# A change to a kernel

A Trainium2 kernel in Tile for eight cores. Each change is traced through the code before it is run; then its result is given, and at the end why.

## The inputs

From the reference program:

~~~python
kernel_name = 'mk_seq_postln_d1_jaxref_r4_2717a1'
~~~

The reference program's inputs, by name, type and shape, before any split over the cores:

~~~text
L0_attn_x: bfloat16 [16, 1024, 256]
L0_attn_Wq: bfloat16 [256, 256]
L0_attn_bq: bfloat16 [256]
L0_attn_Wk: bfloat16 [256, 256]
L0_attn_bk: bfloat16 [256]
L0_attn_Wv: bfloat16 [256, 256]
L0_attn_bv: bfloat16 [256]
L0_attn_Wo: bfloat16 [256, 256]
L0_attn_bo: bfloat16 [256]
L0_ffn_W1: bfloat16 [1024, 256]
L0_ffn_b1: bfloat16 [1024]
L0_ffn_W2: bfloat16 [256, 1024]
L0_ffn_b2: bfloat16 [256]
~~~

## The kernel

This version passes the check below.

~~~python
import math
import numpy as np
import ml_dtypes
import concourse.bass as bass
from concourse import mybir
BF = mybir.dt.bfloat16
F32 = mybir.dt.float32
AF = mybir.ActivationFunctionType
OP = mybir.AluOpType
AX = mybir.AxisListType
PSUM = bass.MemoryType.PSUM
B, S, D, H, HD, DFF = 2, 1024, 256, 16, 16, 1024
EPS_LN = 1e-5
EPS_Q = 1e-5
ALPHA = 1.3
VW = 32
def input_shard_spec():
    return {"L0_attn_x": (("core_a", "core_b", "hbm"), None, None)}
def _tables():
    inv = 1.0 / 10000.0 ** (np.arange(0, HD, 2, dtype=np.float32) / HD)
    fr = np.outer(np.arange(S, dtype=np.float32), inv.astype(np.float32))
    cos, sin = np.cos(fr), np.sin(fr)
    j = (np.arange(128) % HD) // 2
    sign = np.where(np.arange(128) % 2 == 0, -1.0, 1.0)
    ct = cos[:, j].T.astype(np.float32)
    st = (sin[:, j].T * sign[:, None]).astype(np.float32)
    tab = np.stack([ct.reshape(128, 2, 512), st.reshape(128, 2, 512)], axis=2)
    return np.ascontiguousarray(tab.reshape(128, 2048))
def _selectors():
    p = np.arange(128)
    r = p % 32
    sel = np.zeros((128, 8 + 256), np.float32)
    for par in range(2):
        own = (r // 16) == par
        slot = r == (16 if par == 0 else 0)
        sel[:, par * 4 + 0] = own
        sel[:, par * 4 + 1] = slot
        sel[:, par * 4 + 2] = ~slot
        for i in range(128):
            if own[i]:
                sel[i, 8 + par * 128 + (i // 32) * 32 + (16 if par == 0 else 0)] = -ALPHA / 256.0
    return sel
def kernel(tc, ins, outs):
    nc = tc.nc
    x_d = ins["L0_attn_x"]
    out_d = outs[0]
    bf = ml_dtypes.bfloat16
    idm_np = np.zeros((128, 256), np.float32)
    idm_np[:, 0:128] = np.eye(128)
    idm_np[np.arange(128) ^ 1, 128 + np.arange(128)] = 1.0
    idm_d = nc.inline_tensor(idm_np.astype(bf), name="c_idm")
    tab_d = nc.inline_tensor(_tables(), name="c_tab")
    sel_d = nc.inline_tensor(_selectors(), name="c_sel")
    import contextlib
    es = contextlib.ExitStack()
    with es:
        const = es.enter_context(tc.tile_pool(name="const", bufs=1))
        big = es.enter_context(tc.tile_pool(name="big", bufs=1))
        work = es.enter_context(tc.tile_pool(name="work", bufs=2))
        ptp = es.enter_context(tc.tile_pool(name="ptp", bufs=3))
        small = es.enter_context(tc.tile_pool(name="small", bufs=4))
        ps_s = es.enter_context(tc.tile_pool(name="ps_s", bufs=1, space=PSUM))
        ps_o = es.enter_context(tc.tile_pool(name="ps_o", bufs=1, space=PSUM))
        ps_m = es.enter_context(tc.tile_pool(name="ps_m", bufs=2, space=PSUM))
        idm = const.tile([128, 2, 128], BF, name="idm")
        nc.scalar.dma_start(out=idm[:], in_=idm_d[:, :].rearrange("p (r e) -> p r e", r=2))
        ident, swap = idm[:, 0, :], idm[:, 1, :]
        w_nat = {nm: work.tile([128, 2, D], BF, name=f"wn_{nm}", bufs=1) for nm in ("q", "k", "v", "o")}
        def load_w(eng, nm):
            eng.dma_start(out=w_nat[nm][:], in_=ins[f"L0_attn_W{nm}"][:, :].rearrange("(t p) d -> p t d", p=128))
        xs = [[big.tile([128, 4, D], BF, name=f"xs{b}{n}") for n in range(2)] for b in range(B)]
        def load_x(eng, b, n):
            eng.dma_start(out=xs[b][n][:], in_=x_d[b, n * 512:(n + 1) * 512, :].rearrange("(t p) d -> p t d", p=128))
        tab = [const.tile([128, 2, 512], F32, name=f"tab{n}") for n in range(2)]
        bcol = const.tile([128, 3, 2], BF, name="bcol")
        sel = const.tile([128, 8 + 256], F32, name="sel")
        load_w(nc.sync, "k")
        load_x(nc.sync, 0, 0)
        load_w(nc.scalar, "q")
        nc.scalar.dma_start(out=tab[0][:], in_=tab_d[:, 0:1024].rearrange("p (r s) -> p r s", r=2))
        for i, nm in ((0, "q"), (1, "k")):
            nc.gpsimd.dma_start(out=bcol[:, i, :], in_=ins[f"L0_attn_b{nm}"][:].rearrange("(m p) -> p m", p=128))
        load_x(nc.sync, 0, 1)
        nc.sync.dma_start(out=sel[:], in_=sel_d[:, :])
        nc.sync.dma_start(out=tab[1][:], in_=tab_d[:, 1024:2048].rearrange("p (r s) -> p r s", r=2))
        load_w(nc.sync, "v")
        load_w(nc.sync, "o")
        for n in range(2):
            load_x(nc.sync, 1, n)
        w1n = work.tile([128, 8, D], BF, name="w1n", bufs=1)
        nc.sync.dma_start(out=w1n[:], in_=ins["L0_ffn_W1"][:, :].rearrange("(t p) d -> p t d", p=128))
        w2n = work.tile([128, 2, DFF], BF, name="w2n", bufs=1)
        nc.sync.dma_start(out=w2n[:], in_=ins["L0_ffn_W2"][:, :].rearrange("(t p) f -> p t f", p=128))
        warm = const.tile([128, 1], F32, name="warm")
        nc.vector.memset(warm[:], 0.0)
        nc.scalar.activation(out=warm[:], in_=warm[:], func=AF.Exp)
        ones_row = const.tile([1, 128], BF, name="ones_row")
        nc.gpsimd.memset(ones_row[:], 1.0)
        ones_sq = const.tile([128, 128], F32, name="ones_sq")
        nc.gpsimd.memset(ones_sq[:], 1.0)
        mhalf = const.tile([128, 2], F32, name="mhalf")
        nc.gpsimd.memset(mhalf[:], -0.5)
        V, kT, qT, xT = [], [], [], []
        for b in range(B):
            v_ = [big.tile([128, 2, H, VW], BF, name=f"V{b}{t}") for t in range(4)]
            for t in v_:
                nc.gpsimd.memset(t[:, :, :, HD + 1:VW], 0.0)
                nc.gpsimd.memset(t[:, :, :, HD:HD + 1], 1.0)
            V.append(v_)
            kT.append([[big.tile([128, 512], BF, name=f"kT{b}{g}{n}") for n in range(2)] for g in range(4)])
            qT.append([[big.tile([128, 512], BF, name=f"qT{b}{g}{n}") for n in range(2)] for g in range(4)])
            xT.append([big.tile([128, 2, 512], BF, name=f"xT{b}{n}") for n in range(2)])
        nc.gpsimd.dma_start(out=bcol[:, 2, :], in_=ins["L0_attn_bv"][:].rearrange("(m p) -> p m", p=128))
        b1c = const.tile([128, 8], BF, name="b1c")
        nc.gpsimd.dma_start(out=b1c[:], in_=ins["L0_ffn_b1"][:].rearrange("(m p) -> p m", p=128))
        rows = const.tile([1, 2, D], BF, name="rows")
        nc.gpsimd.dma_start(out=rows[:, 0, :], in_=ins["L0_attn_bo"][:].rearrange("(o d) -> o d", o=1))
        nc.gpsimd.dma_start(out=rows[:, 1, :], in_=ins["L0_ffn_b2"][:].rearrange("(o d) -> o d", o=1))
        def msb():
            return ps_m.tile([128, 512], F32, name="ms")
        def msbf(shape):
            return ps_m.tile(shape, BF, name="ms")
        def pro():
            turn[0] ^= 1
            return ps_s.tile([128, 3 - turn[0], 512], F32, name=f"sc{turn[0]}")
        def probf():
            turn[0] ^= 1
            return ps_s.tile([128, 3 - turn[0], 1024], BF, name=f"sc{turn[0]}")
        turn = [1]
        wT = {}
        for nm in ("q", "k"):
            wT[nm] = [const.tile([128, 2, 2, 128], BF, name=f"wT_{nm}{m}") for m in range(2)]
        def prep_qk(nm, m, early=False):
            w = w_nat[nm]
            t = wT[nm][m]
            ps = probf()[:, 0, 0:512] if early else msbf([128, 512])[:]
            for r in range(2):
                for c in range(2):
                    o = (r * 2 + c) * 128
                    nc.tensor.transpose(ps[:, o:o + 128], w[:, m, c * 128:(c + 1) * 128], idm[:, r, :])
            dst = t[:].rearrange("p r c e -> p (r c e)")
            if early:
                nc.scalar.copy(out=dst, in_=ps)
            else:
                nc.vector.tensor_copy(out=dst, in_=ps)
        def prep_plain(nm, eng=None):
            w = w_nat[nm]
            t = const.tile([128, 2, D], BF, name=f"wT_{nm}")
            ps = msbf([128, 2, D])
            for c in range(2):
                for et in range(2):
                    nc.tensor.transpose(ps[:, c, et * 128:(et + 1) * 128], w[:, et, c * 128:(c + 1) * 128], ident)
            if eng is nc.scalar:
                nc.scalar.copy(out=t[:], in_=ps[:])
            else:
                nc.vector.tensor_copy(out=t[:], in_=ps[:])
            wT[nm] = t
        def xt_piece(b, n, early=False):
            ps = probf()[:, 0:2, 0:512] if early else msbf([128, 2, 512])[:]
            for c in range(2):
                for t in range(4):
                    nc.tensor.transpose(ps[:, c, t * 128:(t + 1) * 128], xs[b][n][:, t, c * 128:(c + 1) * 128], ident)
            if early:
                nc.scalar.copy(out=xT[b][n][:, 0, :], in_=ps[:, 0, :])
                nc.vector.tensor_copy(out=xT[b][n][:, 1, :], in_=ps[:, 1, :])
            else:
                nc.vector.tensor_copy(out=xT[b][n][:], in_=ps)
        bias2 = const.tile([128, 2, 2, 2], F32, name="bias2")
        def prep_bias():
            ps = msb()
            for r in range(2):
                nc.tensor.matmul(ps[:, r * 4:r * 4 + 4], idm[:, r, :], bcol[:, 0:2, :].rearrange("p i m -> p (i m)"), start=True, stop=True)
            nc.vector.tensor_copy(out=bias2[:].rearrange("p i r m -> p r i m"), in_=ps[:, 0:8].rearrange("p (r i m) -> p r i m", r=2, i=2))
        bo_bc = const.tile([128, D], F32, name="bo_bc")
        b2_bc = const.tile([128, D], F32, name="b2_bc")
        def prep_rows():
            bvb = const.tile([128, 2, 128], BF, name="bvb")
            for c in range(2):
                nc.gpsimd.tensor_copy(out=bvb[:, c, :], in_=bcol[:, 2, c:c + 1].to_broadcast([128, 128]))
            yield
            ps = msb()
            for c in range(2):
                nc.tensor.matmul(ps[:, 0:D], bvb[:, c, :], wT["o"][:, c, :], start=(c == 0), stop=False)
            nc.tensor.matmul(ps[:, 0:D], ones_row[:], rows[:, 0, :], start=False, stop=True)
            nc.vector.tensor_copy(out=bo_bc[:], in_=ps[:, 0:D])
            yield
            ps = msb()
            nc.tensor.matmul(ps[:, 0:D], ones_row[:], rows[:, 1, :], start=True, stop=True)
            nc.vector.tensor_copy(out=b2_bc[:], in_=ps[:, 0:D])
            yield
        comp = {}
        def proj(b, nm, m, n, early=False):
            i = 0 if nm == "q" else 1
            cp = work.tile([128, 512], BF, name=f"cp_{nm}{m}{n}", bufs=1)
            comp[(b, nm, m, n)] = cp
            ab = []
            big_ps = pro() if early else None
            for r in range(2):
                ps = big_ps[:, r, :] if early else msb()[:]
                for c in range(2):
                    nc.tensor.matmul(ps, wT[nm][m][:, r, c, :], xT[b][n][:, c, :], start=(c == 0), stop=(c == 1))
                t = work.tile([128, 512], F32, name=f"rope{r}")
                nc.vector.scalar_tensor_tensor(out=t[:], in0=ps, scalar=bias2[:, i, r, m:m + 1], in1=tab[n][:, r, :], op0=OP.add, op1=OP.mult)
                ab.append(t)
                if r == 0:
                    yield
            eng = nc.vector if early else nc.gpsimd
            eng.tensor_tensor(out=cp[:], in0=ab[0][:], in1=ab[1][:], op=OP.add)
            yield
        def k_split(b, m, par, n):
            nc.vector.tensor_scalar(out=kT[b][m * 2 + par][n][:], in0=comp[(b, "k", m, n)][:], scalar1=sel[:, par * 4:par * 4 + 1], scalar2=sel[:, par * 4 + 1:par * 4 + 2], op0=OP.mult, op1=OP.add)
        wsel = {}
        def wsel_piece(b, m):
            ks = small.tile([128, 1], F32, name="ks")
            nc.vector.tensor_reduce(out=ks[:], in_=comp[(b, "k", m, 0)][:, 0:256], axis=AX.X, op=OP.add, apply_absolute_value=True)
            w = work.tile([128, 2, 128], BF, name=f"wsel{m}", bufs=1)
            nc.vector.tensor_scalar(out=w[:].rearrange("p a e -> p (a e)"), in0=sel[:, 8:264], scalar1=ks[:], scalar2=None, op0=OP.mult)
            wsel[(b, m)] = w
        absq = {}
        def abs_piece(b, m, n):
            aq = work.tile([128, 512], BF, name=f"aq{m}", bufs=1)
            cq = comp[(b, "q", m, n)]
            nc.vector.scalar_tensor_tensor(out=aq[:], in0=cq[:], scalar=-1.0, in1=cq[:], op0=OP.mult, op1=OP.max)
            absq[(b, m, n)] = aq
        def q_split(b, m, par, n, early=False):
            ps = pro()[:, 0, :] if early else msb()[:]
            nc.tensor.matmul(ps, wsel[(b, m)][:, par, :], absq[(b, m, n)][:], start=True, stop=True)
            nc.vector.scalar_tensor_tensor(out=qT[b][m * 2 + par][n][:], in0=comp[(b, "q", m, n)][:], scalar=sel[:, par * 4 + 2:par * 4 + 3], in1=ps, op0=OP.mult, op1=OP.add)
        def v_piece(b, t2):
            ps = msb()
            for u in range(2):
                t = t2 * 2 + u
                for c in range(2):
                    nc.tensor.matmul(ps[:, u * D:(u + 1) * D], xT[b][t // 4][:, c, (t % 4) * 128:(t % 4 + 1) * 128], wT["v"][:, c, :], start=(c == 0), stop=(c == 1))
            nc.vector.tensor_copy(out=V[b][t2][:, :, :, 0:HD], in_=ps[:].rearrange("p (u h d) -> p u h d", u=2, d=HD))
        w1T = const.tile([128, 2, DFF], BF, name="w1T")
        w2T = const.tile([128, 8, D], BF, name="w2T")
        qw = {}
        def quant(src, n, nm):
            s = small.tile([128, 2], F32, name="gs")
            flat = src[:].rearrange("p a b -> p (a b)")
            for hf in range(2):
                nc.vector.tensor_reduce(out=s[:, hf:hf + 1], in_=flat[:, hf * 1024:(hf + 1) * 1024], axis=AX.X, op=OP.add, apply_absolute_value=True)
                yield
            ps = msb()
            nc.tensor.matmul(ps[:, 0:2], ones_sq[:], s[:], start=True, stop=True)
            th = const.tile([128, 4], F32, name=f"th_{nm}")
            nc.vector.tensor_reduce(out=th[:, 2:3], in_=ps[:, 0:2], axis=AX.X, op=OP.add)
            nc.vector.tensor_scalar(out=th[:, 0:1], in0=th[:, 2:3], scalar1=0.5 / n, scalar2=0.5 * EPS_Q, op0=OP.mult, op1=OP.add)
            nc.vector.tensor_scalar(out=th[:, 1:2], in0=th[:, 0:1], scalar1=-1.0, scalar2=None, op0=OP.mult)
            yield
            neg = work.tile([128, 2048], BF, name="qneg", bufs=1)
            q = work.tile(list(src.shape), BF, name=f"qw_{nm}", bufs=1)
            qf = q[:].rearrange("p a b -> p (a b)")
            nc.vector.tensor_scalar(out=neg[:], in0=flat, scalar1=th[:, 1:2], scalar2=None, op0=OP.is_lt)
            yield
            nc.vector.tensor_scalar(out=qf, in0=flat, scalar1=th[:, 0:1], scalar2=None, op0=OP.is_gt)
            yield
            nc.gpsimd.tensor_tensor(out=qf, in0=qf, in1=neg[:], op=OP.subtract)
            yield
            qw[nm] = q
        def late_prep():
            prep_plain("o")
            yield
            yield from prep_rows()
            yield from quant(w1n, 1024.0 * 256.0, "w1")
            yield from quant(w2n, 1024.0 * 256.0, "w2")
            for c in range(2):
                ps = msbf([128, DFF])
                for t in range(8):
                    nc.tensor.transpose(ps[:, t * 128:(t + 1) * 128], qw["w1"][:, t, c * 128:(c + 1) * 128], ident)
                nc.vector.tensor_copy(out=w1T[:, c, :], in_=ps[:])
                yield
            for hf in range(2):
                ps = msbf([128, 4, D])
                for f in range(4):
                    for dt_ in range(2):
                        ft = hf * 4 + f
                        nc.tensor.transpose(ps[:, f, dt_ * 128:(dt_ + 1) * 128], qw["w2"][:, dt_, ft * 128:(ft + 1) * 128], ident)
                nc.vector.tensor_copy(out=w2T[:, hf * 4:(hf + 1) * 4, :], in_=ps[:])
                yield
        units = [(b, qc, g, kt, j) for b in range(B) for qc in range(2) for g in range(4) for kt in range(8) for j in range(4)]
        steps = []
        while sum(map(len, steps)) < len(units):
            at = sum(map(len, steps))
            steps.append(units[at:at + (2 if len(steps) % 2 else 3)])
        nsteps = len(steps)
        per = nsteps // 4
        rden = const.tile([128, 16, 16], F32, name="rden")
        o_t, pts, acc = {}, {}, {}
        def scores(i):
            us = steps[i]
            W = 3 - i % 2
            ps = ps_s.tile([128, W, 512], F32, name=f"sc{i % 2}")
            for a, (b, qc, g, kt, j) in enumerate(us):
                r = slice(32 * j, 32 * j + 32)
                nc.tensor.matmul(ps[:, a, :], kT[b][g][kt // 4][r, (kt % 4) * 128:(kt % 4 + 1) * 128], qT[b][g][qc][r, :], start=True, stop=True)
            pt = ptp.tile([128, W, 512], BF, name=f"pt{i % 2}")
            nc.scalar.activation(out=pt[:, 0:len(us), :], in_=ps[:, 0:len(us), :], func=AF.Exp, scale=0.25)
            for a, u in enumerate(us):
                pts[u] = pt[:, a, :]
        def pv(u):
            b, qc, g, kt, j = u
            pt = pts.pop(u)
            first = kt == 0 and j == 0
            if first:
                acc[(b, qc, g)] = (ps_o.tile([128, 4, 4, VW], F32, name="acc"), [])
            a, st = acc[(b, qc, g)]
            h = (g // 2) * 8 + 2 * j + g % 2
            for qt in range(4):
                is_st = first and qt == 0
                ins_ = nc.tensor.matmul(
                    a[:, qt, j, :], pt[:, qt * 128:(qt + 1) * 128], V[b][kt // 2][:, kt % 2, h, :],
                    start=is_st, stop=(kt == 7 and j == 3 and qt == 3), skip_group_check=True)
                if is_st:
                    st.append(ins_)
                elif kt == 0:
                    tc.add_manual_dep(ins_.ins, st[0].ins.name, mybir.DependencyInfo(mybir.DependencyClass.NoSync, mybir.DependencyReason.DATA), reason="bank start")
            if kt == 7 and j == 3:
                if g == 0:
                    o_t[(b, qc)] = work.tile([128, 4, D], BF, name="o_t")
                o = o_t[(b, qc)]
                r = rden[:, (b * 2 + qc) * 4 + g, :].rearrange("p (a c) -> p a c", a=4)
                nc.vector.reciprocal(out=r, in_=a[:, :, :, HD])
                ov = o[:].rearrange("p q (m j e d) -> p q m j e d", m=2, j=4, e=2)[:, :, g // 2, :, g % 2, :]
                nc.vector.tensor_tensor(out=ov, in0=a[:, :, :, 0:HD], in1=r.unsqueeze(3).to_broadcast([128, 4, 4, HD]), op=OP.mult)
        def rstd_of(mv):
            r = small.tile([128, 2], F32, name="rstd")
            nc.gpsimd.tensor_scalar(out=r[:], in0=mv[:, :, 1], scalar1=EPS_LN, scalar2=None, op0=OP.add)
            nc.gpsimd.tensor_tensor(out=r[:], in0=r[:], in1=mhalf[:], op=OP.pow)
            return r
        def tail(b, qc):
            o = o_t[(b, qc)]
            x_ = xs[b][qc]
            xb = work.tile([128, 4, D], F32, name="xb", bufs=1)
            for qt in range(4):
                nc.gpsimd.tensor_tensor(out=xb[:, qt, :], in0=x_[:, qt, :], in1=bo_bc[:], op=OP.add)
            ps = msbf([128, 2, 512])
            for qt in range(4):
                for c in range(2):
                    nc.tensor.transpose(ps[:, c, qt * 128:(qt + 1) * 128], o[:, qt, c * 128:(c + 1) * 128], ident)
            oT = work.tile([128, 2, 512], BF, name="oT")
            nc.vector.tensor_copy(out=oT[:], in_=ps[:])
            yield
            x1 = work.tile([128, 4, D], BF, name="x1")
            xr = work.tile([128, 4, D], F32, name="xb", bufs=1)
            pend = []
            def norm(pair, t, mv, r, dst):
                for u in range(2):
                    nc.vector.tensor_scalar(out=dst[:, pair * 2 + u, :], in0=t[:, u, :], scalar1=mv[:, u, 0:1], scalar2=r[:, u:u + 1], op0=OP.subtract, op1=OP.mult)
            def stats(ps, res, pair):
                t = work.tile([128, 2, D], F32, name="t1")
                nc.vector.tensor_tensor(out=t[:], in0=ps[:].rearrange("p (u d) -> p u d", u=2), in1=res[:, pair * 2:pair * 2 + 2, :], op=OP.add)
                mv = small.tile([128, 2, 2], F32, name="mv")
                for u in range(2):
                    bs = small.tile([128, 6], F32, name="bs")
                    nc.vector.bn_stats(out=bs[:], in_=t[:, u, :])
                    nc.vector.bn_aggr(out=mv[:, u, :], in_=bs[:])
                return t, mv, rstd_of(mv)
            for pair in range(2):
                ps = msb()
                for u in range(2):
                    qt = pair * 2 + u
                    for c in range(2):
                        nc.tensor.matmul(ps[:, u * D:(u + 1) * D], oT[:, c, qt * 128:(qt + 1) * 128], wT["o"][:, c, :], start=(c == 0), stop=(c == 1))
                pend.append((pair,) + stats(ps, xb, pair))
                yield
            for pair in range(2):
                pr_, t, mv, r = pend[pair]
                norm(pair, t, mv, r, x1)
                for u in range(2):
                    qt = pair * 2 + u
                    nc.gpsimd.tensor_tensor(out=xr[:, qt, :], in0=x1[:, qt, :], in1=b2_bc[:], op=OP.add)
                yield
            ps = msbf([128, 2, 512])
            for qt in range(4):
                for c in range(2):
                    nc.tensor.transpose(ps[:, c, qt * 128:(qt + 1) * 128], x1[:, qt, c * 128:(c + 1) * 128], ident)
            x1T = work.tile([128, 2, 512], BF, name="x1T")
            nc.vector.tensor_copy(out=x1T[:], in_=ps[:])
            yield
            hT = work.tile([128, 8, 512], BF, name="hT", bufs=1)
            for f in range(8):
                ps = msb()
                for c in range(2):
                    nc.tensor.matmul(ps[:], w1T[:, c, f * 128:(f + 1) * 128], x1T[:, c, :], start=(c == 0), stop=(c == 1))
                nc.vector.tensor_scalar(out=hT[:, f, :], in0=ps[:], scalar1=b1c[:, f:f + 1], scalar2=0.0, op0=OP.add, op1=OP.max)
                yield
            ob = work.tile([128, 4, D], BF, name="ob")
            pend = []
            for pair in range(2):
                ps = msb()
                n = 0
                for u in range(2):
                    qt = pair * 2 + u
                    for f in range(8):
                        nc.tensor.matmul(ps[:, u * D:(u + 1) * D], hT[:, f, qt * 128:(qt + 1) * 128], w2T[:, f, :], start=(f == 0), stop=(f == 7))
                        n += 1
                        if n % 4 == 0 and n < 16:
                            yield
                pend.append((pair,) + stats(ps, xr, pair))
                yield
            for pair in range(2):
                pr_, t, mv, r = pend[pair]
                norm(pair, t, mv, r, ob)
            send(b, qc, ob)
            yield
        outv = out_d[:, :, :].rearrange("(r b) (c t p) d -> b c p r t d", b=2, c=2, p=128)
        def send(b, qc, ob):
            ev = work.tile([128, 8, 4, D], BF, name="ev", bufs=1)
            with tc.collective(replica_groups=[list(range(8))], shared_outs=[ev[:]], sems=1) as cc:
                (recv,) = cc.sems
                cc.remote_dma_broadcast_einops(ev[:].rearrange("p r t d -> p r (t d)"), ob[:].rearrange("p t d -> p (t d)"), remote_sem=recv, repeat="R p f -> S p R f")
                cc.wait_inc(recv, 16, acquire=[ev[:]])
            for r in range(8):
                (nc.sync if r % 2 else nc.scalar if (b, qc) == (1, 1) else nc.sync).dma_start(out=outv[b, qc][:, r], in_=ev[:, r, :, :])
        def drain(gen):
            for _ in gen:
                pass
        es.enter_context(tc.manual_schedule(engines={mybir.EngineType.PE, mybir.EngineType.Activation, mybir.EngineType.DVE}))
        prep_qk("k", 0, early=True)
        prep_bias()
        prep_qk("q", 0, early=True)
        xt_piece(0, 0, early=True)
        drain(proj(0, "k", 0, 0, early=True))
        drain(proj(0, "q", 0, 0, early=True))
        k_split(0, 0, 0, 0)
        wsel_piece(0, 0)
        abs_piece(0, 0, 0)
        q_split(0, 0, 0, 0, early=True)
        xt_piece(0, 1, early=True)
        prep_plain("v", nc.scalar)
        drain(proj(0, "k", 0, 1, early=True))
        k_split(0, 0, 0, 1)
        v_piece(0, 0)
        def rest0():
            b = 0
            v_piece(b, 1)
            yield
            k_split(b, 0, 1, 0)
            k_split(b, 0, 1, 1)
            v_piece(b, 2)
            yield
            q_split(b, 0, 1, 0)
            yield
            v_piece(b, 3)
            yield
            prep_qk("k", 1)
            yield
            yield from proj(b, "k", 1, 0)
            prep_qk("q", 1)
            wsel_piece(b, 1)
            yield
            yield from proj(b, "q", 1, 0)
            abs_piece(b, 1, 0)
            yield from proj(b, "k", 1, 1)
            q_split(b, 1, 0, 0)
            for n in range(2):
                k_split(b, 1, 0, n)
            yield
            q_split(b, 1, 1, 0)
            for n in range(2):
                k_split(b, 1, 1, n)
            yield
            for m in range(2):
                yield from proj(b, "q", m, 1)
                abs_piece(b, m, 1)
                for par in range(2):
                    q_split(b, m, par, 1)
                    yield
        def batch(b):
            for n in range(2):
                xt_piece(b, n)
                yield
            for m in range(2):
                yield from proj(b, "k", m, 0)
                wsel_piece(b, m)
                yield from proj(b, "k", m, 1)
                for n in range(2):
                    yield from proj(b, "q", m, n)
                    abs_piece(b, m, n)
                    k_split(b, m, 0, n)
                    k_split(b, m, 1, n)
                    for par in range(2):
                        q_split(b, m, par, n)
                        yield
                    if m == 0:
                        for t2 in range(2):
                            v_piece(b, n * 2 + t2)
                            yield
        fills = [(0, lambda: rest0()), (0, lambda: late_prep()), (0, lambda: batch(1)),
                 (per + 2, lambda: tail(0, 0)), (2 * per + 2, lambda: tail(0, 1)), (3 * per + 2, lambda: tail(1, 0))]
        cur = [None]
        def fill(i):
            while True:
                if cur[0] is None:
                    if not fills or fills[0][0] > i:
                        return
                    cur[0] = fills.pop(0)[1]()
                try:
                    next(cur[0])
                    return
                except StopIteration:
                    cur[0] = None
        held = []
        scores(0)
        for i in range(nsteps):
            if i + 1 < nsteps:
                scores(i + 1)
            if i > 0:
                us = held + steps[i - 1]
                held = []
                for n, u in enumerate(us):
                    if u[3] == 0 and u[4] == 0 and n > 0:
                        held = us[n:]
                        break
                    pv(u)
            fill(i)
        for u in held + steps[-1]:
            pv(u)
        print("LEFT", len(fills), cur[0] is not None)
        while cur[0] is not None or fills:
            fill(10 ** 6)
        drain(tail(1, 1))
~~~

## The check

Each version is built for the chip and then run in the instruction-level simulator with its race detector on. The run must end, and the outputs must be finite and agree with the reference within bounds. A version can fail by a data race, a semaphore race, a deadlock, NaN or inf, wrong values, a read of memory that it has not written, or a refusal by the build. The simulator fills memory that was never written with NaN and refuses most reads of bytes that still belong to an earlier tile. Tile gives a tile its slot at its first write; tiles of one tag take their slots in the order in which the code first writes them, while other ready work may be reordered; a deadlock over slots is found when the kernel is built.

## Change 1, to the kernel above

~~~diff
--- before.py
+++ after.py
@@ -91,6 +91,8 @@
         nc.sync.dma_start(out=w1n[:], in_=ins["L0_ffn_W1"][:, :].rearrange("(t p) d -> p t d", p=128))
         w2n = work.tile([128, 2, DFF], BF, name="w2n", bufs=1)
         nc.sync.dma_start(out=w2n[:], in_=ins["L0_ffn_W2"][:, :].rearrange("(t p) f -> p t f", p=128))
+        zeros = work.tile([128, 512], BF, name="rope0")
+        nc.vector.memset(zeros[:], 0.0)
         warm = const.tile([128, 1], F32, name="warm")
         nc.vector.memset(warm[:], 0.0)
         nc.scalar.activation(out=warm[:], in_=warm[:], func=AF.Exp)
@@ -127,6 +129,10 @@
             turn[0] ^= 1
             return ps_s.tile([128, 3 - turn[0], 1024], BF, name=f"sc{turn[0]}")
         turn = [1]
+        def heat(n):
+            ps = ps_o.tile([128, 512], F32, name="acc")
+            for _ in range(n):
+                nc.tensor.matmul(ps[:], zeros[:, 0:128], zeros[:], start=True, stop=True)
         wT = {}
         for nm in ("q", "k"):
             wT[nm] = [const.tile([128, 2, 2, 128], BF, name=f"wT_{nm}{m}") for m in range(2)]
@@ -177,36 +183,36 @@
             bvb = const.tile([128, 2, 128], BF, name="bvb")
             for c in range(2):
                 nc.gpsimd.tensor_copy(out=bvb[:, c, :], in_=bcol[:, 2, c:c + 1].to_broadcast([128, 128]))
-            yield
+            yield 2
             ps = msb()
             for c in range(2):
                 nc.tensor.matmul(ps[:, 0:D], bvb[:, c, :], wT["o"][:, c, :], start=(c == 0), stop=False)
             nc.tensor.matmul(ps[:, 0:D], ones_row[:], rows[:, 0, :], start=False, stop=True)
             nc.vector.tensor_copy(out=bo_bc[:], in_=ps[:, 0:D])
-            yield
+            yield 1
             ps = msb()
             nc.tensor.matmul(ps[:, 0:D], ones_row[:], rows[:, 1, :], start=True, stop=True)
             nc.vector.tensor_copy(out=b2_bc[:], in_=ps[:, 0:D])
-            yield
+            yield 1
         comp = {}
         def proj(b, nm, m, n, early=False):
             i = 0 if nm == "q" else 1
             cp = work.tile([128, 512], BF, name=f"cp_{nm}{m}{n}", bufs=1)
             comp[(b, nm, m, n)] = cp
             ab = []
-            big_ps = pro() if early else None
+            big_ps = pro() if early is True else None
             for r in range(2):
-                ps = big_ps[:, r, :] if early else msb()[:]
+                ps = big_ps[:, r, :] if early is True else msb()[:]
                 for c in range(2):
                     nc.tensor.matmul(ps, wT[nm][m][:, r, c, :], xT[b][n][:, c, :], start=(c == 0), stop=(c == 1))
                 t = work.tile([128, 512], F32, name=f"rope{r}")
                 nc.vector.scalar_tensor_tensor(out=t[:], in0=ps, scalar=bias2[:, i, r, m:m + 1], in1=tab[n][:, r, :], op0=OP.add, op1=OP.mult)
                 ab.append(t)
                 if r == 0:
-                    yield
+                    yield 1
             eng = nc.vector if early else nc.gpsimd
             eng.tensor_tensor(out=cp[:], in0=ab[0][:], in1=ab[1][:], op=OP.add)
-            yield
+            yield 1
         def k_split(b, m, par, n):
             nc.vector.tensor_scalar(out=kT[b][m * 2 + par][n][:], in0=comp[(b, "k", m, n)][:], scalar1=sel[:, par * 4:par * 4 + 1], scalar2=sel[:, par * 4 + 1:par * 4 + 2], op0=OP.mult, op1=OP.add)
         wsel = {}
@@ -218,7 +224,7 @@
             wsel[(b, m)] = w
         absq = {}
         def abs_piece(b, m, n):
-            aq = work.tile([128, 512], BF, name=f"aq{m}", bufs=1)
+            aq = work.tile([128, 512], BF, name=f"aq{m}{n}", bufs=1)
             cq = comp[(b, "q", m, n)]
             nc.vector.scalar_tensor_tensor(out=aq[:], in0=cq[:], scalar=-1.0, in1=cq[:], op0=OP.mult, op1=OP.max)
             absq[(b, m, n)] = aq
@@ -241,27 +247,27 @@
             flat = src[:].rearrange("p a b -> p (a b)")
             for hf in range(2):
                 nc.vector.tensor_reduce(out=s[:, hf:hf + 1], in_=flat[:, hf * 1024:(hf + 1) * 1024], axis=AX.X, op=OP.add, apply_absolute_value=True)
-                yield
+                yield 1
             ps = msb()
             nc.tensor.matmul(ps[:, 0:2], ones_sq[:], s[:], start=True, stop=True)
             th = const.tile([128, 4], F32, name=f"th_{nm}")
             nc.vector.tensor_reduce(out=th[:, 2:3], in_=ps[:, 0:2], axis=AX.X, op=OP.add)
             nc.vector.tensor_scalar(out=th[:, 0:1], in0=th[:, 2:3], scalar1=0.5 / n, scalar2=0.5 * EPS_Q, op0=OP.mult, op1=OP.add)
             nc.vector.tensor_scalar(out=th[:, 1:2], in0=th[:, 0:1], scalar1=-1.0, scalar2=None, op0=OP.mult)
-            yield
+            yield 1
             neg = work.tile([128, 2048], BF, name="qneg", bufs=1)
             q = work.tile(list(src.shape), BF, name=f"qw_{nm}", bufs=1)
             qf = q[:].rearrange("p a b -> p (a b)")
             nc.vector.tensor_scalar(out=neg[:], in0=flat, scalar1=th[:, 1:2], scalar2=None, op0=OP.is_lt)
-            yield
+            yield 1
             nc.vector.tensor_scalar(out=qf, in0=flat, scalar1=th[:, 0:1], scalar2=None, op0=OP.is_gt)
-            yield
+            yield 1
             nc.gpsimd.tensor_tensor(out=qf, in0=qf, in1=neg[:], op=OP.subtract)
-            yield
+            yield 1
             qw[nm] = q
         def late_prep():
             prep_plain("o")
-            yield
+            yield 1
             yield from prep_rows()
             yield from quant(w1n, 1024.0 * 256.0, "w1")
             yield from quant(w2n, 1024.0 * 256.0, "w2")
@@ -270,7 +276,7 @@
                 for t in range(8):
                     nc.tensor.transpose(ps[:, t * 128:(t + 1) * 128], qw["w1"][:, t, c * 128:(c + 1) * 128], ident)
                 nc.vector.tensor_copy(out=w1T[:, c, :], in_=ps[:])
-                yield
+                yield 1
             for hf in range(2):
                 ps = msbf([128, 4, D])
                 for f in range(4):
@@ -278,7 +284,7 @@
                         ft = hf * 4 + f
                         nc.tensor.transpose(ps[:, f, dt_ * 128:(dt_ + 1) * 128], qw["w2"][:, dt_, ft * 128:(ft + 1) * 128], ident)
                 nc.vector.tensor_copy(out=w2T[:, hf * 4:(hf + 1) * 4, :], in_=ps[:])
-                yield
+                yield 1
         units = [(b, qc, g, kt, j) for b in range(B) for qc in range(2) for g in range(4) for kt in range(8) for j in range(4)]
         steps = []
         while sum(map(len, steps)) < len(units):
@@ -341,7 +347,7 @@
                     nc.tensor.transpose(ps[:, c, qt * 128:(qt + 1) * 128], o[:, qt, c * 128:(c + 1) * 128], ident)
             oT = work.tile([128, 2, 512], BF, name="oT")
             nc.vector.tensor_copy(out=oT[:], in_=ps[:])
-            yield
+            yield 2
             x1 = work.tile([128, 4, D], BF, name="x1")
             xr = work.tile([128, 4, D], F32, name="xb", bufs=1)
             pend = []
@@ -364,28 +370,28 @@
                     for c in range(2):
                         nc.tensor.matmul(ps[:, u * D:(u + 1) * D], oT[:, c, qt * 128:(qt + 1) * 128], wT["o"][:, c, :], start=(c == 0), stop=(c == 1))
                 pend.append((pair,) + stats(ps, xb, pair))
-                yield
+                yield 1 + pair
             for pair in range(2):
                 pr_, t, mv, r = pend[pair]
                 norm(pair, t, mv, r, x1)
                 for u in range(2):
                     qt = pair * 2 + u
                     nc.gpsimd.tensor_tensor(out=xr[:, qt, :], in0=x1[:, qt, :], in1=b2_bc[:], op=OP.add)
-                yield
+                yield 1 + pair
             ps = msbf([128, 2, 512])
             for qt in range(4):
                 for c in range(2):
                     nc.tensor.transpose(ps[:, c, qt * 128:(qt + 1) * 128], x1[:, qt, c * 128:(c + 1) * 128], ident)
             x1T = work.tile([128, 2, 512], BF, name="x1T")
             nc.vector.tensor_copy(out=x1T[:], in_=ps[:])
-            yield
+            yield 2
             hT = work.tile([128, 8, 512], BF, name="hT", bufs=1)
             for f in range(8):
                 ps = msb()
                 for c in range(2):
                     nc.tensor.matmul(ps[:], w1T[:, c, f * 128:(f + 1) * 128], x1T[:, c, :], start=(c == 0), stop=(c == 1))
                 nc.vector.tensor_scalar(out=hT[:, f, :], in0=ps[:], scalar1=b1c[:, f:f + 1], scalar2=0.0, op0=OP.add, op1=OP.max)
-                yield
+                yield 1 + f // 7
             ob = work.tile([128, 4, D], BF, name="ob")
             pend = []
             for pair in range(2):
@@ -397,14 +403,14 @@
                         nc.tensor.matmul(ps[:, u * D:(u + 1) * D], hT[:, f, qt * 128:(qt + 1) * 128], w2T[:, f, :], start=(f == 0), stop=(f == 7))
                         n += 1
                         if n % 4 == 0 and n < 16:
-                            yield
+                            yield 1
                 pend.append((pair,) + stats(ps, xr, pair))
-                yield
+                yield 1 + pair
             for pair in range(2):
                 pr_, t, mv, r = pend[pair]
                 norm(pair, t, mv, r, ob)
             send(b, qc, ob)
-            yield
+            yield 1
         outv = out_d[:, :, :].rearrange("(r b) (c t p) d -> b c p r t d", b=2, c=2, p=128)
         def send(b, qc, ob):
             ev = work.tile([128, 8, 4, D], BF, name="ev", bufs=1)
@@ -418,90 +424,114 @@
             for _ in gen:
                 pass
         es.enter_context(tc.manual_schedule(engines={mybir.EngineType.PE, mybir.EngineType.Activation, mybir.EngineType.DVE}))
+        heat(10)
         prep_qk("k", 0, early=True)
+        prep_qk("q", 0, early=True)
+        heat(3)
+        xt_piece(0, 0, early=True)
         prep_bias()
-        prep_qk("q", 0, early=True)
-        xt_piece(0, 0, early=True)
         drain(proj(0, "k", 0, 0, early=True))
         drain(proj(0, "q", 0, 0, early=True))
         k_split(0, 0, 0, 0)
         wsel_piece(0, 0)
         abs_piece(0, 0, 0)
         q_split(0, 0, 0, 0, early=True)
-        xt_piece(0, 1, early=True)
-        prep_plain("v", nc.scalar)
-        drain(proj(0, "k", 0, 1, early=True))
-        k_split(0, 0, 0, 1)
-        v_piece(0, 0)
         def rest0():
             b = 0
+            prep_plain("v", nc.vector)
+            xt_piece(b, 1)
+            yield 0
+            v_piece(b, 0)
+            yield 1
+            yield from proj(b, "k", 0, 1, early=2)
             v_piece(b, 1)
-            yield
+            yield 1
+            k_split(b, 0, 0, 1)
+            v_piece(b, 2)
+            yield 1
+            q_split(b, 0, 1, 0)
             k_split(b, 0, 1, 0)
             k_split(b, 0, 1, 1)
-            v_piece(b, 2)
-            yield
-            q_split(b, 0, 1, 0)
-            yield
+            yield 1
             v_piece(b, 3)
-            yield
+            yield 1
             prep_qk("k", 1)
-            yield
+            yield 1
+            prep_qk("q", 1)
+            yield 1
             yield from proj(b, "k", 1, 0)
-            prep_qk("q", 1)
+            yield from proj(b, "q", 1, 0)
             wsel_piece(b, 1)
-            yield
-            yield from proj(b, "q", 1, 0)
+            yield from proj(b, "k", 1, 1)
             abs_piece(b, 1, 0)
-            yield from proj(b, "k", 1, 1)
+            k_split(b, 1, 0, 0)
+            k_split(b, 1, 1, 0)
+            yield 2
             q_split(b, 1, 0, 0)
-            for n in range(2):
-                k_split(b, 1, 0, n)
-            yield
+            yield 1
             q_split(b, 1, 1, 0)
-            for n in range(2):
-                k_split(b, 1, 1, n)
-            yield
-            for m in range(2):
-                yield from proj(b, "q", m, 1)
-                abs_piece(b, m, 1)
-                for par in range(2):
-                    q_split(b, m, par, 1)
-                    yield
+            k_split(b, 1, 0, 1)
+            k_split(b, 1, 1, 1)
+            yield 1
+            yield from proj(b, "q", 0, 1)
+            yield from proj(b, "q", 1, 1)
+            abs_piece(b, 0, 1)
+            yield 1
+            q_split(b, 0, 0, 1)
+            abs_piece(b, 1, 1)
+            yield 1
+            q_split(b, 0, 1, 1)
+            yield 1
+            q_split(b, 1, 0, 1)
+            yield 1
+            q_split(b, 1, 1, 1)
+            yield 1
         def batch(b):
             for n in range(2):
                 xt_piece(b, n)
-                yield
+                yield 2
             for m in range(2):
                 yield from proj(b, "k", m, 0)
+                yield from proj(b, "k", m, 1)
                 wsel_piece(b, m)
-                yield from proj(b, "k", m, 1)
+                yield from proj(b, "q", m, 0)
+                k_split(b, m, 0, 0)
+                k_split(b, m, 1, 0)
+                yield from proj(b, "q", m, 1)
+                k_split(b, m, 0, 1)
+                k_split(b, m, 1, 1)
+                abs_piece(b, m, 0)
+                if m == 0:
+                    for t2 in range(2):
+                        v_piece(b, t2)
+                        yield 1
+                abs_piece(b, m, 1)
+                if m == 0:
+                    for t2 in range(2):
+                        v_piece(b, t2 + 2)
+                        yield 1
+                else:
+                    yield 2
                 for n in range(2):
-                    yield from proj(b, "q", m, n)
-                    abs_piece(b, m, n)
-                    k_split(b, m, 0, n)
-                    k_split(b, m, 1, n)
                     for par in range(2):
                         q_split(b, m, par, n)
-                        yield
-                    if m == 0:
-                        for t2 in range(2):
-                            v_piece(b, n * 2 + t2)
-                            yield
-        fills = [(0, lambda: rest0()), (0, lambda: late_prep()), (0, lambda: batch(1)),
-                 (per + 2, lambda: tail(0, 0)), (2 * per + 2, lambda: tail(0, 1)), (3 * per + 2, lambda: tail(1, 0))]
-        cur = [None]
+                        yield 1
+        todo = [(0, rest0), (0, late_prep), (0, lambda: batch(1)),
+                (per + 2, lambda: tail(0, 0)), (2 * per + 2, lambda: tail(0, 1)), (3 * per + 2, lambda: tail(1, 0))]
+        active = []
         def fill(i):
-            while True:
-                if cur[0] is None:
-                    if not fills or fills[0][0] > i:
-                        return
-                    cur[0] = fills.pop(0)[1]()
+            while len(active) < 2 and todo and todo[0][0] <= i:
+                active.append([todo.pop(0)[1](), 0])
+            for ent in list(active):
+                if ent[1] > i:
+                    continue
                 try:
-                    next(cur[0])
+                    ent[1] = i + next(ent[0])
+                    if ent[1] == i:
+                        ent[1] = i + next(ent[0])
                     return
                 except StopIteration:
-                    cur[0] = None
+                    active.remove(ent)
         held = []
         scores(0)
         for i in range(nsteps):
@@ -518,7 +548,8 @@
             fill(i)
         for u in held + steps[-1]:
             pv(u)
-        print("LEFT", len(fills), cur[0] is not None)
-        while cur[0] is not None or fills:
-            fill(10 ** 6)
+        i = nsteps
+        while todo or active:
+            fill(i)
+            i += 1
         drain(tail(1, 1))
~~~

### Trace

**Step 1. Hunks in order.**
- `zeros`: a BF [128,512] tile in `work` under tag `rope0` (bufs=2), memset on VectorE.
- `heat(n)`: a `ps_o` tile of tag `acc` (bufs=1), n matmuls of zeros.
- `prep_rows`, `proj`, `quant`, `late_prep`, `tail`: yields carry delays. `proj` tests `early is True`, so 2 selects `ms` PSUM with a VectorE add.
- `aq{m}` becomes `aq{m}{n}`: four tags instead of two.
- Preamble: heats added, `prep_bias` moved after `xt_piece(0,0)`. `xt_piece(0,1)`, `prep_plain("v")`, `proj k 0 1`, `k_split(0,0,0,1)` and `v_piece(0,0)` move into `rest0`.
- `rest0` and `batch` reordered.
- `fill`: two active generators with due times.
- The final loop advances `i`.

**Step 2. `zeros` and `heat`.** Does a slot stay held? `zeros` takes one `rope0` slot of 2048 bytes (the F32 size). Its last reader is `heat(3)`, before any `proj` on PE. The first `proj` takes the other slot and the second reuses the slot of `zeros` after that read. `heat(10)`, `heat(3)` and then `pv` write `acc` in that order. [128,512] F32 and [128,4,4,32] F32 are both 2 KiB, one bank. The heats are never read, so each release depends only on earlier PE work. All heat values are 0 and every matmul has `start=True`. The first `pv` matmul also has `start=True`, which the Trainium skill's PSUM page says clears the bank's written-bits for the quadrants it writes; all 128 partitions are written. The moving operand has 512 columns, which is legal.

**Step 3. Preamble PSUM.** `turn` starts at 1. `prep_qk k` takes sc0 (3 banks), `prep_qk q` sc1, `xt_piece` sc0 with `[:, 0:2, 0:512]`, `proj k` sc1 with r = 0,1 of 2, `proj q` sc0, `q_split` sc1. Then `scores(0)` takes sc0 after `proj q` is read, and `scores(1)` takes sc1 after `q_split` is read. Every reader is emitted earlier. `bias2` is written by `prep_bias`, before its first read in `proj`. Banks remain 5+1+2 = 8.

**Step 4. Does `rest0` write each tile before its reader is emitted?** Steps hold 3,2,3,2 units, so step 2k starts at unit 5k. `scores(i+1)` and `pv(steps[i-1])` precede `fill(i)`.
- fill(0): `prep_plain v`, `xt_piece(0,1)`, `yield 0`; `ent[1] == i` triggers a second `next`, which runs `v_piece(0,0)`. `pv` of unit 0 comes at i=1: in time.
- fill(1), fill(2): `proj k 0 1`. fill(3): `v_piece(0,1)`; unit 8 is in step 3, pv at i=4: in time.
- fill(4): `k_split(0,0,0,1)`. Unit 16 (kt=4) is in step 6 = units 15,16,17, whose scores are emitted at i=5 before fill(5). One fill of margin, sufficient. `v_piece(0,2)` is also here, needed at i=7.
- fill(5): kT and qT of g=1; unit 32 is in step 12, emitted at i=11.
- fill(6): V[0][3]; unit 24 is in step 9, pv at i=10.
- fill(7)–(8) `prep_qk` m=1; (9)–(12) k10 and q10; (13)–(14) `wsel_piece` and k11; (15) abs and n=0 splits, yield 2.
- fill(17): qT[0][2][0]; unit 64 is in step 25, scores at i=24. fill(18): qT[0][3][0] and the n=1 splits; unit 96 is in step 38.
- fill(19)–(22) q01 and q11, (23) abs, (24)–(27) the four qc=1 tiles; unit 128 is in step 51, emitted at i=50.

**Step 5. Late prep and batch.** `late_prep` gets fill(16) for `prep_plain("o")`. At fill(28) `rest0` stops and `late_prep` writes `bvb`, yielding 2. At fill(29) `batch` joins and does `xt_piece(1,0)`. `late_prep` then holds 30–47 (bo, b2, six slices per quant, four transposes). At 48 it stops and `batch` does `xt_piece(1,1)`, yielding 2. From 50: projections to 57, V pieces 58–61, q splits 62–65; m=1 projections 66–73, 74 with yield 2, q splits 76–79. The first b=1 unit, 256, is in step 102, emitted at i=101. All kT, qT and V of b=1 exist by then. The bufs=1 tags `cp_*`, `aq*` and `wsel*` are rewritten only after `rest0` ended, so no b=0 reader follows. Two `proj` generators are never active together.

**Step 6. Can two tails deadlock?** `xb` has bufs=1 (shared with `xr`) and `t1` has bufs=2, held from `stats` to `norm`. An interleaved second tail could wait in VectorE order on a read emitted later. There are 204 full steps covering 510 units plus one of 2, so nsteps=205 and per=51; thresholds are 53, 104, 155.
- tail(0,0): first slice at 75, stats 80 and 81, norms 83 and 84, `x1T` 86, hT 88–95, second matmul from 97, stats at 100 and 104, then due 106.
- tail(0,1) joins at 104, but tail(0,0) comes first in `active` and takes that fill. At 105 tail(0,1) runs its first slice: `xb` writes and `oT`. The last reads of tail(0,0)'s `xr` were emitted at 104, so the slot is freed by earlier work.
- 106: tail(0,0) norms and sends, freeing both `t1`. 107: it stops, and tail(0,1) runs its first `stats`.

The overlap is exactly one slice, which touches neither `t1` nor `hT`. tail(0,1) ends at 134. tail(1,0) runs 155–184. Then `todo` and `active` are empty at 205, and `drain(tail(1,1))` runs alone.

**Step 7. Do the tails have inputs?** Unit 127 is pv'd at i=51, unit 255 (step 102) at i=103, unit 383 (step 153) at i=154; each precedes its tail. The third `o_t` is allocated near i=115, after the first was read at 75. `ms` tiles held across yields in the second matmul never coexist with another tail's.

**Step 8. SBUF bytes.** const 29,696; big 65,536; work 99,328 with four `aq`; ptp 15,360; small 640. The total is 210,560. The skill's SBUF page gives about 208 KiB usable. The remainder is about 2,300 bytes, tight but inside.

**Step 9. Operands.** `early=2` adds two SBUF tiles on VectorE from partition 0. `prep_plain` with `nc.vector` falls to the `tensor_copy` branch. GpSimd gets no PSUM operand. The removed early blocks had no explicit waits, and all semaphores there are generated.

**Step 10. Weighing.** No fault was found. The riskiest new access is the scores read of `kT[0][0][1]` in step 6, closed by `k_split(b, 0, 0, 1)` at fill(4), before i=5. The next is the `xb` overlap at 105, closed by `stats(ps, xr, pair)` at 104. Residual risk lies in the thin SBUF margin and in slot behaviour not printed. The forecast is a pass.

Verdict before the run: it passes the check (chance of passing: 86 in 100).

### Result

The version passed the check.

## Why change 1 passed

A near version deadlocked:

~~~text
concourse.bass_interp.DeadlockException: Deadlock detected!
Tile aq0_1606 (needed by I-1607, InstTensorScalarPtr from kernel.py::229) is waiting for a slot of tag 'aq0' (without tag= or offset=, a tile's tag is its name) of pool 'work' (bufs=1); all of that tag's slots are held by aq0_1561.
Tile ms_1651 (needed by I-1652, InstMatmult from kernel.py::233) is waiting for a slot of tag 'ms' (without tag= or offset=, a tile's tag is its name) of pool 'ps_m' (bufs=2); all of that tag's slots are held by ms_1608, ms_1632.
If the tiles on a line above must be live at the same time, raise bufs= for their tag or give some of them another tag.
[cut]
~~~

From that version to this one:

~~~diff
--- before.py
+++ after.py
@@ -225,5 +225,5 @@
         absq = {}
         def abs_piece(b, m, n):
-            aq = work.tile([128, 512], BF, name=f"aq{m}", bufs=1)
+            aq = work.tile([128, 512], BF, name=f"aq{m}{n}", bufs=1)
             cq = comp[(b, "q", m, n)]
             nc.vector.scalar_tensor_tensor(out=aq[:], in0=cq[:], scalar=-1.0, in1=cq[:], op0=OP.mult, op1=OP.max)
~~~

The easiest place to break is the q part of `batch`. Within one m, `abs_piece(b, m, 0)` and `abs_piece(b, m, 1)` are now both issued before the first `q_split(b, m, par, n)`, which reads n=0. Both tiles must therefore be live at once. `name=f"aq{m}{n}"` gives each its own tag and slot, so the second write waits for no later read.

The near version differs only in `name=f"aq{m}"` with `bufs=1`. Its message has `aq0_1606`, needed by an InstTensorScalarPtr in `abs_piece`, waiting for the slot held by `aq0_1561`. These are likely n=1 and n=0 of m=0 in `batch(1)`.

VectorE order is fixed by `manual_schedule`, so the copies of the two following `v_piece` calls stand behind that blocked write. `ms_1608` and `ms_1632` are likely their PSUM tiles, filling both `ms` slots. `ms_1651`, for the `q_split` matmul that would read the first `aq0`, then gets none, which closes the cycle.

The rule, from the check's text and the message: a tile takes its slot at its first write, and a tag's slots bound how many of its tiles live together. In `rest0` each m's n=0 readers precede its n=1 write, so one slot per m suffices there. The earlier kernel's `batch` also ran both `q_split` calls of one n before the next `abs_piece`.

The trace in hindsight. The forecast was right. Step 5 came nearest: it cleared `aq*` only across batches, with "no b=0 reader follows", and did not follow n=0 against n=1 inside `batch`, where the near version locks. Step 8 counted "four `aq`" tiles but only for space, and step 10 named other accesses as riskiest. The recount agrees: 205 steps, `per` 51, thresholds 53, 104 and 155, and 210,560 bytes, which leaves about 2,300. The result settles the doubts over the thin SBUF margin and over slots for this build; it settles nothing about the chip.

To carry over. When reordering lets a second tile of a bufs=1 tag be written before the first one's readers are issued on fixed-order engines, check that each tile live at that point has its own slot, inside one generator as well as between them.
